# A change to a kernel

A Trainium2 kernel in raw Bass. Each change is traced through the code before it is run; then its result is given, and at the end why.

## The inputs

From the reference program:

~~~python
kernel_name = 'mk_early_fusion_embed_d1_tok_img768_r4_dbb2b8'
~~~

The reference program's inputs, by name, type and shape:

~~~text
x: float32 [32, 3, 84, 84]
x_txt: int32 [32, 128]
L0_tok_conv_w: float32 [192, 3, 16, 16]
L0_tok_conv_b: float32 [192]
L0_tok_wq: float32 [192, 192]
L0_tok_bq: float32 [192]
L0_tok_wk: float32 [192, 192]
L0_tok_bk: float32 [192]
L0_tok_wv: float32 [192, 192]
L0_tok_bv: float32 [192]
L0_tok_wo: float32 [192, 192]
L0_tok_bo: float32 [192]
L0_txt_quantum_params: float32 [8000, 3, 6, 2]
L0_txt_post_w: float32 [192, 6]
L0_txt_post_b: float32 [192]
L0_attn_w_qkv: float32 [192, 2304]
L0_attn_b_qkv: float32 [2304]
L0_attn_w_out: float32 [768, 192]
L0_attn_b_out: float32 [192]
L0_ffn_gate_w: float32 [192, 16]
L0_ffn_gate_b: float32 [16]
L0_ffn_bias: float32 [16]
L0_ffn_Wu: float32 [16, 192, 128]
L0_ffn_bu: float32 [16, 128]
L0_ffn_Wg: float32 [16, 192, 128]
L0_ffn_bg: float32 [16, 128]
L0_ffn_Wd: float32 [16, 128, 192]
L0_ffn_bd: float32 [16, 192]
L0_ffn_sWu: float32 [192, 128]
L0_ffn_sbu: float32 [128]
L0_ffn_sWg: float32 [192, 128]
L0_ffn_sbg: float32 [128]
L0_ffn_sWd: float32 [128, 192]
L0_ffn_sbd: float32 [192]
~~~

## The kernel

This version passes the check below. Parts that the changes do not touch are left out, as marked.

~~~python
from contextlib import ExitStack
import numpy as np
import concourse.bass as bass
from concourse import mybir
F32 = mybir.dt.float32
F32R = mybir.dt.float32r
BF16 = mybir.dt.bfloat16
I32 = mybir.dt.int32
U32 = mybir.dt.uint32
ALU = mybir.AluOpType
ACT = mybir.ActivationFunctionType
AX = mybir.AxisListType
ENG = mybir.EngineType
P = 128
NB = 32
BB = 4
TURNS = NB // BB
TXT = 128
IMG = 25
SLOT = 32
SEQ = TXT + IMG
SPAN = TXT + SLOT
TILES = BB + 1
D = 192
DB = D - P
PIX = 768
KP = PIX // P
HEADS, HD = 12, 16
HT = HEADS // 4
VD = HD + 1
QK = 768
KQ = QK // P
E, HID = 16, 128
ES = E + 1
G = 8
NQ = 6
FFPAD = TILES * P
STATES = 6
TWO_PI = 6.283185
CHUNKS = ((0, 8), (8, 16), (16, 32))
EARLY = 8
ROUND = 12582912.0
BIG = 3.0e38
SENTINEL, PICKED = -3.2e38, 3.2e38
EPS = 1e-5
RSQRT_MAGIC = float(0x5f1ffff9)
ROOT_SCALE = 0.375
ROOT_B = 0.703952253 * ROOT_SCALE
ROOT_A = 2.38924456 * ROOT_B
C1, S1, CP1, SP1, C2, S2, CP2, SP2, C3, S3 = [NQ * i for i in range(10)]
NTRIG = NQ * 10
GROUPS = 1
GT = TURNS // GROUPS
TPG = GT * TILES
TOPK = 4
GTOK = GT * BB * SEQ
CAP = GTOK + P
DUMMY = E * CAP
TRASH = DUMMY + P
XROWS = TRASH + GT * P * TOPK
BLOCKS = (GTOK * TOPK - E) // P + E
PAIRS = BLOCKS // 2
MAXDUM = 16
assert BLOCKS == 2 * PAIRS and BLOCKS - GTOK * TOPK // P <= MAXDUM
WCOL = P + 2 * DB
ROW = WCOL + 2 * E
NTOK = TURNS * TILES * P
YTRASH = NTOK * TOPK
YROWS = YTRASH + GROUPS * 2 * E * P
SLOTS_X, SLOTS_Y, SLOTS_T = 8, 4, 8
WA_H, WA_L, WB, WD_H, WD_L, WCOLS = 0, 256, 512, 768, 960, 1152
STAGE_COLS = 960
STAGES = 2
K_IOTA, K_VALID, K_TOK, K_PAD, K_BLK, K_MASK, K_END = np.cumsum([0, E, TILES, TILES, GT * TOPK, 2, BB]).tolist()
def order():
    image = {0: 0.00, 1: 1.34, 2: 2.34, 3: 4.28, 4: 5.49, 5: 6.72, "evT": 7.34, 6: 7.52, "embA": 8.34, "embB": 9.00, 7: 8.42, 8: 9.97, 9: 10.45}
    attend = {0: 11.59, 1: 12.69, 2: 13.58, 3: 16.11, 4: 17.07, 5: 17.78, "5b": 19.62, 6: 20.58, 7: 21.32, 8: 21.71}
    route = {0: 23.54, 1: 24.24, 2: 25.53, "2b": 26.26, 3: 27.93, 4: 29.61, 5: 31.77, 6: 32.79, 7: 32.82}
    weights = {0: 2.81, 1: 4.49, 2: 5.23, 3: 11.53}
    steps = [(10 * t + at, stage, i, t) for t in range(TURNS)
             for stage, ats in (("image", image), ("attend", attend), ("route", route), ("weights", weights)) for i, at in ats.items()]
    return [s[1:] for s in sorted(steps)]
ORDER = order()
def passed(step, at):
    return sum(s[:2] == step for s in ORDER[:ORDER.index(at)])
SHARED_LAST = 6
SEQUENCE = [(kind, g, i) for g in range(GROUPS)
            for kind, i0, i1 in (("shared", 0, TPG // 2 - SHARED_LAST), ("expert", 0, PAIRS), ("shared", TPG // 2 - SHARED_LAST, TPG // 2))
            for i in range(i0, i1)]
NPAIR = len(SEQUENCE)
LOADS = [sum(1 if SEQUENCE[p][0] == "shared" else 2 for p in range(q % SLOTS_X, q + 1, SLOTS_X)) for q in range(NPAIR)]
TILE_LOADS = [sum(1 if m % TILES < BB else BB for m in range(k % SLOTS_T, k + 1, SLOTS_T)) for k in range(TURNS * TILES)]
EXPERTS = [sum(s[0] == "expert" for s in SEQUENCE[:q]) for q in range(NPAIR + 1)]
FIRST_SUM = TPG // 2 + PAIRS + 6
EARLY_SUMS = (GROUPS - 1) * TPG
BT = 4
assert GROUPS == 1
def lane(turn):
    return turn // GT * 2 + turn % 2
def nth(turn):
    return turn % GT // 2 + 1
class Chain:
    def __init__(self, eng, sem):
        self.eng, self.sem, self.n = eng, sem, 0
    def mark(self, ins):
        self.n += 1
        ins.then_inc(self.sem, 1)
    def wait(self):
        self.eng.wait_ge(self.sem, self.n)
    def link(self, ins):
        self.mark(ins)
        self.wait()
def early_fusion(nc, patches, tokens, conv_w, conv_b, wq, wk, wv, wo, tok_const, params, post_w,
# ... lines 114 to 116 left out
    with ctx:
        def sb(name, shape, dt=F32):
            return ctx.enter_context(nc.sbuf_tensor(name, shape, dt))
        def sem(name):
            return ctx.enter_context(nc.semaphore(name))
        bank = [ctx.enter_context(nc.psum_tensor(f"bank{i}", [P, 512], F32)) for i in range(8)]
        c0, c1, c2, a0, a1, a2, r0, r1 = bank
        xs = [nc.dram_tensor(f"xs{g}", (XROWS, ROW), F32, kind="Internal").ap() for g in range(GROUPS)]
        xd = nc.dram_tensor("xd", (NTOK, WCOL), F32, kind="Internal").ap()
        bugd = nc.dram_tensor("bugd", (2, ES, 2 * HID), F32, kind="Internal").ap()
        ytok = nc.dram_tensor("ytok", (YROWS, D), F32, kind="Internal").ap()
        p0 = ExitStack()
        def sb0(name, shape):
            return p0.enter_context(nc.sbuf_tensor(name, shape, F32))
        trig = sb0("trig", [P, NTRIG, NB])
        tables_of = []
        for i, (t0, t1) in enumerate(CHUNKS):
            n = t1 - t0
            shapes = dict(Mt=(6, NQ), AT=(3, NQ), AM=(6, NQ), PZ=(4,), TL=(4,), E01=(4,), E11=(4,), W4=(8, 4), PS=(2, 2, 2), PD=(2, 2, 2),
                          T1=(2, 2, 2), T2=(2, 2, 2), T3=(2, 2, 2), RR=(2, 2, 2), HH=(2, 2, 2), QX=(2,), QY=(2,), QZ=(2,), AA=(3, 3),
                          SM=(8,), ZV=(NQ,), XV=(NQ,), LS=(NQ, STATES, 4), KT=(NQ, 2, 4), TS=(STATES, 2, 4))
            tables_of.append({name: sb0(f"{name}_{i}", [P, *shape, n]) for name, shape in shapes.items()})
        p0.close()
        wx = sb("wx", [P, ES, WCOLS], F32R)
        ident = sb("ident", [P, P])
        bug = sb("bug", [P, 2 * HID], F32R)
        bdn = sb("bdn", [P, D])
        wkeep = sb("wkeep", [P, TURNS * TILES, ES])
        table = [sb(f"table{g}", [P, 4], I32) for g in range(GROUPS)]
        starts = [sb(f"starts{g}", [P, E], I32) for g in range(GROUPS)]
# ... lines 147 to 150 left out
        def sb1(name, shape, dt=F32):
            return p1.enter_context(nc.sbuf_tensor(name, shape, dt))
# ... lines 153 to 155 left out
        KB = DB + 1 + 2 * BB
# ... lines 157 to 161 left out
        MA, MB = sb1("MA", [P, D + 1]), sb1("MB", [DB + 1, D + 1])
        OA, OB = sb1("OA", [P, D]), sb1("OB", [DB + 1, D])
# ... lines 164 to 225 left out
        XT, UG, Y, AT_ = bank[0:2], bank[2:4], bank[4:6], bank[6:8]
        xr = sb("xr", [P, SLOTS_X, 2, ROW])
        hl_h, hl_l = sb("hl_h", [P, 2, 4 * P], F32R), sb("hl_l", [P, 2, 4 * P], F32R)
        wb2 = sb("wb2", [DB + 2, ES, 2 * HID], F32R)
        wt = sb("wt", [ES, 2, BT * P])
        glu, act_t = sb("glu", [P, 2, 2, HID]), sb("act_t", [P, 2, 2, HID])
        a_h, a_l = sb("a_h", [P, 2, 2 * P], F32R), sb("a_l", [P, 2, 2 * P], F32R)
        ysb = sb("ysb", [P, SLOTS_Y, 2, D])
        yidx = sb("yidx", [P, SLOTS_Y, 2], I32)
        yt = sb("yt", [P, SLOTS_T, TOPK, D])
        ot = sb("ot", [P, SLOTS_T, D])
        h2f = h2[:, :, :].rearrange("p t d -> p (t d)")
        stage = [h2f[:, (TURNS - 2) * TILES * D + i * STAGE_COLS:(TURNS - 2) * TILES * D + (i + 1) * STAGE_COLS] for i in range(STAGES)]
        BIGW = KQ * (D + 1)
        wbig = [h2f[:, i * 7 * D:i * 7 * D + BIGW] for i in range(2)]
        bias_raw = h2f[:, 17 * D:17 * D + 2 * HID]
        par_early = x2A[:, 0:EARLY * 36].rearrange("p (t k) -> p t k", t=EARLY)
        round_early = x2B[:, 0:EARLY * NTRIG]
        par_late = rowbuf[0][:, :, :].rearrange("p t d -> p (t d)")[:, 0:(NB - EARLY) * 36].rearrange("p (t k) -> p t k", t=NB - EARLY)
        round_late = rowbuf[1][:, :, :].rearrange("p t d -> p (t d)")[:, 0:(NB - EARLY) * NTRIG]
        names = """tokens_in patches_in conv_in proj_in ident_in loads_big txt_in gate_in consts_in init_out0 init_out1 bias_in
            stage0_in stage1_in stage_high stage_free mm_big products_ready
            par_first_in par_in angles_first angles_late trig_first trig_late ev_ready consts_ready pool_setup pool_own dve_own act_own
            conv_done t_ready tproj_done qT_ready v_ready kdiag_ready iscore_done iprob_sub iprob_exp iprobT_done iprobT_act
            ipv_done io_ready ioT_done io_act iout_done evT_done evT_ready embA_done embB_done h_ready
            nmr_ready xn_act xn_dve xT_done xT_act xT_dve y_done y_act y_dve ascore_done nbias_ready prob_ready pimg_ready
            pT_done pT_act pT_dve z_done z_act z_dve aout_done h2_ready nmr2_ready x2n_act x2n_dve dup_ready bug_ready bug_out wb_in wb_experts_in wkeepT_done wkeepT_ready bias_done xd_out0 xd_out1 xd_out2 xd_out3 xd_out4
            xd_out5 xd_out6 xd_out7
            x2_done x2_act x2_dve gate_done lsub_ready lexp_ready keep_ready order_ready ksum_ready pos_done slot_ready rank_ready
            scattered0 scattered1 scattered2 scattered3 cnt_done table_ready
            xr_in0 xr_in1 xr_in2 xr_in3 xr_in4 xr_in5 xr_in6 xr_in7 xt_done high_ready low_ready lowB_ready ug_done sl_ready act_ready at_done ah_ready al_ready dn_done y0_ready y1_ready
            yidx_ready y_out0 y_out1 y_out2 y_out3 yt_clear yt_in0 yt_in1 yt_in2 yt_in3 yt_in4 yt_in5 yt_in6 yt_in7 h2_added sum_ready
            out_stored0 out_stored1 out_stored2 out_stored3 out_stored4 out_stored5 out_stored6 out_stored7""".split()
        S = {n: sem(n) for n in names}
        def at(eng, name, count):
            if count > 0:
                eng.wait_ge(S[name], count)
        block = ctx.enter_context(nc.Block())
        def chunks(width):
            step = STAGE_COLS // width
            return [(e, min(ES, e + step)) for e in range(0, ES, step)]
        UG_CHUNKS, WD_CHUNKS = chunks(HID), chunks(D)
        staged = [(kind, e0, e1) for kind in ("uA", "gA", "uB", "gB") for e0, e1 in UG_CHUNKS] \
            + [("d", e0, e1) for e0, e1 in WD_CHUNKS]
        def piece(step, turn):
            i = 4 * (turn - 3) + step - 3
            return i if 0 <= i < len(staged) else None
        def weights_of(kind, e0, e1):
            if kind == "d":
                return wx[:, e0:e1, WD_H:WD_H + D], wx[:, e0:e1, WD_L:WD_L + D]
            c = HID if kind[0] == "g" else 0
            if kind[1] == "A":
                return wx[:, e0:e1, WA_H + c:WA_H + c + HID], wx[:, e0:e1, WA_L + c:WA_L + c + HID]
            both = wx[:, e0:e1, WB + c:WB + c + HID]
            return both, wx[DB:P, e0:e1, WB + c:WB + c + HID]
        def run(eng, image, attend, route, weights=None):
            for stage_, step, turn in ORDER:
                if stage_ != "weights":
                    (image if stage_ == "image" else attend if stage_ == "attend" else route)(step, turn)
                elif weights and piece(step, turn) is not None:
                    weights(piece(step, turn))
        def counts_bank(turn):
            return c2 if turn < TURNS - 1 else r1
        def tile_of(turn, t):
            return turn * TILES + t
        def circuit_consts(eng, own, chunk):
            T = tables_of[chunk]
            Mt, LS, TL, HH = (T[n] for n in ("Mt", "LS", "TL", "HH"))
            own.mark(eng.memset(Mt[:, 2, :, :], 1.0))
            own.mark(eng.memset(LS[:, 0, :, :, :], 0.0))
            own.mark(eng.memset(TL[:, 3, :], 1.0))
            own.mark(eng.memset(HH[:, :, :, :, :], 0.0))
# ... lines 298 to 311 left out
        def circuit(eng, own, chunk):
            T = tables_of[chunk]
            Mt, AT, AM, PZ, TL, E01, E11, W4, PS, PD, T1, T2, T3, RR, HH, QX, QY, QZ, AA, SM, ZV, XV, LS, KT, TS = T.values()
            def tt(out_, a, b, op):
                own.mark(eng.tensor_tensor(out_, a, b, op))
            def cp(out_, a):
                own.mark(eng.tensor_copy(out_, a))
# ... lines 319 to 323 left out
            X, Y, Z, X_, NY = (Mt[:, r, :, :] for r in (0, 1, 3, 4, 5))
            AX, AY, AZ = (AT[:, r, :, :] for r in range(3))
# ... lines 326 to 384 left out
            def transfer(j):
                tt(TS[:, :, :, :, :].rearrange("p v b s t -> p v b (s t)"),
                   KT[:, j, :, :, :].rearrange("p b s t -> p b (s t)").unsqueeze(1).to_broadcast([P, STATES, 2, 4 * n]),
                   LS[:, j - 1, :, :, :].rearrange("p v s t -> p v (s t)").unsqueeze(2).to_broadcast([P, STATES, 2, 4 * n]), mul)
            def gather_states(j):
                for q in range(2):
                    o = LS[:, j, :, 1:3, :] if q == 0 else LS[:, j, :, 0:4:3, :]
                    tt(o, TS[:, :, :, q, :], TS[:, :, :, 2 + q, :], add)
# ... lines 393 to 486 left out
        def _(sp):
            def load(dst, src, name):
                sp.dma_start(dst, src).then_inc(S[name], 16)
            def load_stage(i):
                kind, e0, e1 = staged[i]
                at(sp, "stage_free", i - STAGES + 1)
                src, width = {"uA": (wuA_in, HID), "gA": (wgA_in, HID), "uB": (wuB_in, HID), "gB": (wgB_in, HID),
                              "d": (wd, D)}[kind]
                load(stage[i % STAGES][:, 0:(e1 - e0) * width], src[:, e0 * width:e1 * width], f"stage{i % STAGES}_in")
# ... lines 496 to 525 left out
            def image_(s, turn):
                if s == 1 and turn + 1 < TURNS:
                    sp.wait_ge(S["conv_done"], turn + 1)
                    load(patch_sb[:, :, :], patches[turn + 1], "patches_in")
            def attend(s, turn):
                if s == 8:
                    sp.wait_ge(S["dup_ready"], turn + 1)
                    sp.dma_start(xd[turn * TILES * P:(turn + 1) * TILES * P, :].rearrange("(t p) c -> p t c", p=P),
                                 rowbuf[turn % 2][:, :, 0:WCOL]).then_inc(S[f"xd_out{turn}"], 16)
            def init_rows(g):
                sp.wait_ge(S["table_ready"], 2 * (g + 1))
                for e0 in range(0, E, 4):
                    _, rows = nc.values_load_multi_w_load_instructions(starts[g][0:1, e0:e0 + 4], engines=[ENG.SP],
                                                                       min_val=0, max_val=DUMMY - P)
                    for r in rows:
                        sp.dma_start(xs[g][bass.ds(r, P), :], init_in[g, 0]).then_inc(S[f"init_out{g}"], 16)
            def route(s, turn):
                return
            def weights(i):
                if i == 0:
                    sp.wait_ge(S["bug_ready"], 1)
                    for k in range(2):
                        sp.dma_start(bugd[k], bug[k * SLOT:k * SLOT + ES, :].bitcast(F32)).then_inc(S["bug_out"], 16)
                if i + STAGES < len(staged):
                    load_stage(i + STAGES)
            def image(s, turn):
                image_(s, turn)
                if s == 7 and turn == 2:
                    sp.wait_ge(S["ev_ready"], TURNS)
                    for i in range(STAGES):
                        load_stage(i)
            run(sp, image, attend, route, weights)
            def low_weights(e0, e1, name):
                load(wb2[0:DB, e0:e1, :].bitcast(F32), wx[0:DB, e0:e1, WB:WB + 2 * HID].bitcast(F32), name)
            def load_pair(q):
                kind, g, i = SEQUENCE[q]
                m = q - SLOTS_X
                if q == 0:
                    sp.wait_ge(S["aout_done"], TILES * TURNS)
                    sp.wait_ge(S["x2n_act"], 3 * TURNS)
                    sp.wait_ge(S["x2n_dve"], 2 * TURNS)
                    sp.wait_ge(S["bug_out"], 32)
                    load(wb2[DB:DB + 2, :, :].bitcast(F32), bugd, "wb_in")
# ... lines 569 to 574 left out
                if kind == "shared":
                    for turn in sorted({(g * TPG + 2 * i + j) // TILES for j in range(2)}):
                        sp.wait_ge(S[f"xd_out{turn}"], 16)
                    t0 = (g * TPG + 2 * i) * P
                    sp.dma_start(dst[:, :, 0:WCOL], xd[t0:t0 + 2 * P, :].rearrange("(j p) c -> p j c", p=P)).then_inc(S[f"xr_in{q % SLOTS_X}"], 16)
                    return
                if i == 0:
                    sp.wait_ge(S["table_ready"], 2 * (g + 1))
                    for k in range(2):
                        sp.wait_ge(S[f"scattered{2 * g + k}"], 16 * TPG * TOPK // 2)
                    sp.wait_ge(S[f"init_out{g}"], 16 * (1 + E))
                _, regs = nc.values_load_multi_w_load_instructions(table[g][i:i + 1, 0:4], engines=[ENG.SP],
                                                                   min_val=0, max_val=DUMMY)
                for j in range(2):
                    sp.dma_start(dst[:, j, :], xs[g][bass.ds(regs[2 + j], P), :]).then_inc(S[f"xr_in{q % SLOTS_X}"], 16)
            loads_t = [0]
            def load_tile(k):
                g, t = k // TPG, k % TILES
                for slot in range(SLOTS_Y):
                    sp.wait_ge(S[f"y_out{slot}"], 32 * len(range(slot, PAIRS * (g + 1), SLOTS_Y)))
                sp.wait_ge(S["yt_clear"], 1)
                at(sp, "sum_ready", (k - SLOTS_T) // 2 + 1)
                dst = yt[:, k % SLOTS_T, :, :].rearrange("p r d -> p (r d)")
                src = ytok[k * P * TOPK:(k + 1) * P * TOPK, :].rearrange("(p r) d -> p (r d)", r=TOPK)
                if t < BB:
                    sp.dma_start(dst, src).then_inc(S[f"yt_in{k % SLOTS_T}"], 16)
                else:
                    for j in range(BB):
                        rows = slice(j * SLOT, j * SLOT + IMG)
                        sp.dma_start(dst[rows], src[rows]).then_inc(S[f"yt_in{k % SLOTS_T}"], 16)
            for q in range(NPAIR):
                kind, g, i = SEQUENCE[q]
                if q == SLOTS_X:
                    init_rows(g)
                load_pair(q)
                if q == 3:
                    low_weights(0, E, "wb_experts_in")
                k = q - FIRST_SUM
                if 0 <= k < EARLY_SUMS:
                    load_tile(k)
            for k in range(EARLY_SUMS, TURNS * TILES):
                load_tile(k)
            for slot in range(SLOTS_T):
                sp.wait_ge(S[f"out_stored{slot}"], 16 * TILE_LOADS[TURNS * TILES - SLOTS_T + slot])
        @block.gpsimd
        def _(pool):
            def gather(par, t0, t1, name):
                for t in range(t0, t1):
                    pool.indirect_dma_start(out=par[:, t - t0, :], out_offset=None, in_=params,
                                            in_offset=bass.IndirectOffsetOnAxis(ap=idx_sb[:, t:t + 1].bitcast(U32), axis=0))\
                        .then_inc(S[name], 16)
            own = Chain(pool, S["pool_own"])
            def tt(out_, a, b, op):
                own.mark(pool.tensor_tensor(out_, a, b, op))
            pool.wait_ge(S["tokens_in"], 16)
            gather(par_early, 0, EARLY, "par_first_in")
            for buf in (kdiag[:, :, :, :], pimg[:, :, :], kpad[0][:, :, 0:8], kpad[1][:, :, 0:8], kpad[2][:, :, 0:8],
                        kpad[3][:, :, 0:8], scan[0][:, 0:8], scan[1][:, 0:8], gsum[:, :, G:G + 4], sbias[:, :, E:E + 4]):
                pool.memset(buf, SENTINEL if buf.shape[-1] == 4 else 0.0).then_inc(S["pool_setup"], 1)
            for buf in (ev[:, :, NQ:NQ + 1], wkeep[:, :, E:ES]):
                pool.memset(buf, 1.0).then_inc(S["pool_setup"], 1)
# ... lines 636 to 649 left out
            def image(s, turn):
                return
            def attend(s, turn):
                return
            def route(s, turn):
                if s == 5:
                    pool.wait_ge(S["keep_ready"], turn + 1)
                    src = kpad[2 * (turn % 2)]
                    for n, shift in enumerate((1, 2, 4)):
# ... lines 659 to 661 left out
                        src = dst
                    pool.tensor_tensor(kpad[3][:, :, 8:], src[:, :, 8:], src[:, :, 0:E], ALU.add).then_inc(S["rank_ready"], 1)
                    own.mark(pool.tensor_scalar(tokb[:, :], kc[:, K_TOK:K_PAD], float(turn * TILES * P * TOPK), None, ALU.add))
                    own.wait()
                    pool.wait_ge(S["rank_ready"], turn + 1)
                    if turn >= 2:
                        pool.wait_ge(S[f"scattered{lane(turn - 2)}"], 16 * TILES * TOPK * nth(turn - 2))
                    pool.tensor_tensor(rowbuf[turn % 2][:, :, WCOL + 1:ROW:2], kpad[3][:, :, 8:],
                                       tokb[:, :].unsqueeze(2).to_broadcast([P, TILES, E]), ALU.add).then_inc(S["order_ready"], 1)
                if s == 7:
# ... lines 672 to 674 left out
                    for t in range(TILES):
                        for r in range(TOPK):
                            pool.indirect_dma_start(
                                out=xs[turn // GT], in_=rowbuf[turn % 2][:, t, :], in_offset=None,
                                out_offset=bass.IndirectOffsetOnAxis(ap=slot_i[turn % 2][:, t, r:r + 1].bitcast(U32), axis=0))\
                                .then_inc(S[f"scattered{lane(turn)}"], 16)
            run(pool, image, attend, route)
            pool.wait_ge(S["aout_done"], TILES * TURNS)
            pool.wait_ge(S["x2n_act"], 3 * TURNS)
            pool.wait_ge(S["x2n_dve"], 2 * TURNS)
            for turn in range(TURNS):
                pool.wait_ge(S[f"xd_out{turn}"], 16)
            for k in range(2 * GROUPS):
                pool.wait_ge(S[f"scattered{k}"], 16 * TPG * TOPK // 2)
            pool.memset(yt[:, :, :, :], 0.0).then_inc(S["yt_clear"], 1)
            def scatter(q):
                kind, g, i = SEQUENCE[q]
                if kind == "shared":
                    return
                n = EXPERTS[q]
                pool.wait_ge(S["yidx_ready"], 2 * (n + 1))
                for j, name in enumerate(("y0_ready", "y1_ready")):
                    pool.wait_ge(S[name], q + 1)
                    pool.indirect_dma_start(
                        out=ytok, in_=ysb[:, n % SLOTS_Y, j, :], in_offset=None,
                        out_offset=bass.IndirectOffsetOnAxis(ap=yidx[:, n % SLOTS_Y, j:j + 1].bitcast(U32), axis=0))\
                        .then_inc(S[f"y_out{n % SLOTS_Y}"], 16)
            for q in range(NPAIR):
                scatter(q)
            pool.wait_ge(S["y0_ready"], NPAIR)
            pool.wait_ge(S["y1_ready"], NPAIR)
            for k in range(0, TURNS * TILES, 2):
                for j in range(2):
                    pool.wait_ge(S[f"yt_in{(k + j) % SLOTS_T}"], 16 * TILE_LOADS[k + j])
                last = yt[:, k % SLOTS_T:k % SLOTS_T + 2, TOPK - 1, :]
                pool.tensor_tensor(last, last, h2[:, k:k + 2, :], ALU.add).then_inc(S["h2_added"], 1)
        @block.scalar
        def _(act):
            def copy(dst, src, name):
                nc.scalar.copy(dst, src).then_inc(S[name], 1)
            def sines(dst, src, raw, done):
                act.wait_ge(S[raw], 1)
                nc.scalar.activation(dst, src.rearrange("p (a t) -> p a t", t=dst.shape[2]), ACT.Sin, scale=TWO_PI)\
                  .then_inc(S[done], 1)
# ... lines 719 to 721 left out
            by_image = lambda ap: ap.rearrange("p (b q) -> p b q", b=BB)
            def normalize(dst, src, stat, tiles, done):
                for t in tiles:
                    nc.scalar.activation(dst[t], src[t], ACT.Identity, bias=stat["nmr"][:, t:t + 1], scale=stat["rstd"][:, t:t + 1])\
                      .then_inc(S[done], 1)
# ... lines 727 to 758 left out
            def attend(s, turn):
# ... lines 760 to 793 left out
                if s == 8:
                    act.wait_ge(S["nmr2_ready"], turn + 1)
                    if turn >= 2:
                        act.wait_ge(S[f"scattered{lane(turn - 2)}"], 16 * TILES * TOPK * nth(turn - 2))
                        act.wait_ge(S[f"xd_out{turn - 2}"], 16)
                    normalize([rowbuf[turn % 2][:, t, 0:D] for t in range(TILES)],
                              [h2[:, tile_of(turn, t), :] for t in range(TILES)], ln[1], range(3), "x2n_act")
                    act.wait_ge(S["x2n_act"], 3 * (turn + 1))
                    act.wait_ge(S["x2n_dve"], 2 * (turn + 1))
                    buf = rowbuf[turn % 2]
                    copy(buf[:, :, P + DB:WCOL], buf[:, :, P:P + DB], "dup_ready")
            def route(s, turn):
                if s == 0:
                    act.wait_ge(S["x2_done"], 2 * turn + 1)
                    copy(x2A[:, 0:BB * TXT], r0[:, :], "x2_act")
                    copy(x2B[0:DB + 1, 0:BB * TXT], r1[0:DB + 1, :], "x2_act")
                if s == "2b":
                    act.wait_ge(S["lsub_ready"], turn + 1)
                    nc.scalar.activation(lg[:, :, :], lg[:, :, :], ACT.Exp).then_inc(S["lexp_ready"], 1)
            def weights(i):
                kind, e0, e1 = staged[i]
                if i == 0:
                    act.wait_ge(S["bias_in"], 32)
                    copy(bug[:, :], bias_raw, "stage_high")
                act.wait_ge(S[f"stage{i % STAGES}_in"], 16 * (i // STAGES + 1))
                width = D if kind == "d" else HID
                copy(weights_of(kind, e0, e1)[0], stage[i % STAGES][:, 0:(e1 - e0) * width].rearrange("p (e d) -> p e d", d=width),
                     "stage_high")
            run(act, image, attend, route, weights)
            def split_high(q):
                if q >= NPAIR:
                    return
                act.wait_ge(S["xt_done"], q + 1)
                at(act, "ug_done", q - 1)
                copy(hl_h[:, q % 2, :], XT[q % 2][:, :], "high_ready")
            def gate_act(q):
                act.wait_ge(S["ug_done"], q + 1)
                at(act, "act_ready", q - 1)
                nc.scalar.activation(glu[:, q % 2, :, :], UG[q % 2][:, :].rearrange("p (j n) -> p j n", j=2)[:, :, 0:HID], ACT.Silu)\
                  .then_inc(S["sl_ready"], 1)
            def act_high(q):
                act.wait_ge(S["at_done"], q + 1)
                at(act, "dn_done", 2 * (q - 1))
                copy(a_h[:, q % 2, :], AT_[q % 2][:, 0:2 * P], "ah_ready")
            def weigh(q):
                kind, g, i = SEQUENCE[q]
                if kind == "shared":
                    return
                n = EXPERTS[q]
                _, regs = nc.values_load_multi_w_load_instructions(
                    table[g][i:i + 1, 0:4], engines=[ENG.Activation], min_val=0, max_val=E - 1,
                    skip_runtime_bounds_check_because="the table's first two numbers are kept within the experts when it is made")
                act.wait_ge(S["dn_done"], 2 * q + 1)
                at(act, f"y_out{n % SLOTS_Y}", 32 * (n // SLOTS_Y))
                w = xr[:, q % SLOTS_X, 0, WCOL:ROW].rearrange("p (e k) -> p e k", k=2)[:, bass.ds(regs[0], 1), 0]
                nc.scalar.activation(ysb[:, n % SLOTS_Y, 0, :], Y[0][:, 0:D], ACT.Copy, scale=w).then_inc(S["y0_ready"], 1)
            def store_tile(k):
                turn, t = k // TILES, k % TILES
                act.wait_ge(S["sum_ready"], k // 2 + 1)
                if t < BB:
                    act.dma_start(out[turn * BB + t, IMG:SEQ, :], ot[:, k % SLOTS_T, :]).then_inc(S[f"out_stored{k % SLOTS_T}"], 16)
                else:
                    for j in range(BB):
                        act.dma_start(out[turn * BB + j, 0:IMG, :], ot[j * SLOT:j * SLOT + IMG, k % SLOTS_T, :])\
                            .then_inc(S[f"out_stored{k % SLOTS_T}"], 16)
            split_high(0)
            for q in range(NPAIR + 2):
                split_high(q + 1)
                if q < NPAIR:
                    gate_act(q)
                if 1 <= q <= NPAIR:
# ... lines 865 to 870 left out
            def token_weights(n):
                if n >= TURNS * TILES // BT:
                    return
                act.wait_ge(S["wkeepT_done"], n + 1)
                at(act, "bias_done", 2 * (n - 1))
                copy(wt[:, n % 2, :], AT_[n % 2][0:ES, :], "wkeepT_ready")
# ... lines 877 to 883 left out
        def _(dve):
            v = nc.vector
            own = Chain(dve, S["dve_own"])
            def copy(dst, src, name):
                v.tensor_copy(dst, src).then_inc(S[name], 1)
            def carry_wait():
                own.mark(v.memset(spare[:, :], 0.0))
            def ln_stats(src, stat, t):
                own.mark(v.bn_stats(stat["stats"][:, t, :], src))
            def ln_finish(stat, done):
# ... lines 894 to 910 left out
                v.scalar_tensor_tensor(out=stat["nmr"][:, :], in0=mv[:, :, 0], scalar=-1.0, in1=rstd[:, :],
                                       op0=ALU.mult, op1=ALU.mult).then_inc(S[done], 1)
            def normalize(dst, src, stat, tiles, done):
                for t in tiles:
                    v.tensor_scalar(dst[t], src[t], stat["mv"][:, t, 0:1], stat["rstd"][:, t:t + 1],
                                    ALU.subtract, ALU.mult).then_inc(S[done], 1)
# ... lines 917 to 935 left out
            def products(first):
                if first:
                    dve.wait_ge(S["mm_big"], 2)
                    v.tensor_copy(MA[:, :], a0[:, 0:D + 1]).then_inc(S["products_ready"], 1)
                    v.tensor_copy(MB[:, :], a1[0:DB + 1, 0:D + 1]).then_inc(S["products_ready"], 1)
                    return
                dve.wait_ge(S["mm_big"], 4)
                v.tensor_copy(OA[:, :], r0[:, 0:D]).then_inc(S["products_ready"], 1)
                own.link(v.tensor_copy(OB[:, :], r1[0:DB + 1, 0:D]))
                v.tensor_tensor(OB[DB:DB + 1, :], OB[DB:DB + 1, :], bo_sb[DB:DB + 1, :], ALU.add).then_inc(S["products_ready"], 1)
            def image(s, turn):
# ... lines 947 to 949 left out
                if s == 0:
                    if turn == 0:
                        dve.wait_ge(S["conv_in"], 48)
                    dve.wait_ge(S["conv_done"], turn + 1)
                    v.tensor_scalar(tA[:, :], c0[:, 0:P], conv_bA[:, 0:1], None, ALU.add).then_inc(S["t_ready"], 1)
# ... lines 955 to 1052 left out
                              [h2[:, tile_of(turn, t), :] for t in range(TILES)], ln[1], (3, 4), "x2n_dve")
            def route(s, turn):
# ... lines 1055 to 1096 left out
                if s == 6:
# ... lines 1098 to 1101 left out
                    if turn >= 2:
                        dve.wait_ge(S[f"scattered{lane(turn - 2)}"], 16 * TILES * TOPK * nth(turn - 2))
                    own.link(v.tensor_tensor(slotv[:, :, :], counts_bank(turn)[:, 0:TILES * E].rearrange("p (t e) -> p t e", t=TILES),
                                             kc[:, K_IOTA:K_VALID].unsqueeze(1).to_broadcast([P, TILES, E]), ALU.add))
# ... lines 1106 to 1111 left out
                    own.link(v.tensor_tensor(top8[:, BB, 0:TOPK], top8[:, BB, 0:TOPK], pads, ALU.add))
                    v.tensor_scalar(slot_i[turn % 2][:, :, :], top8[:, :, 0:TOPK], -1.0, None, ALU.add).then_inc(S["slot_ready"], 1)
                if s == 7 and turn % GT == GT - 1:
                    tables(turn // GT)
            def tables(g):
# ... lines 1117 to 1139 left out
                own.wait()
                v.tensor_tensor(table[g][:, 0:2], t2[0], t2[4], ALU.add).then_inc(S["table_ready"], 1)
                v.scalar_tensor_tensor(out=table[g][:, 2:4], in0=t2[0], scalar=float(CAP), in1=t2[5],
                                       op0=ALU.mult, op1=ALU.add).then_inc(S["table_ready"], 1)
            def weights(i):
                kind, e0, e1 = staged[i]
                if i == 0:
                    dve.wait_ge(S["stage_high"], 1)
                    dve.wait_ge(S["bias_in"], 32)
                    low = slice(SLOT, 2 * SLOT)
                    v.tensor_tensor(bug[low, :], bias_raw[low, :], bug[low, :].bitcast(F32), ALU.subtract).then_inc(S["bug_ready"], 1)
# ... lines 1151 to 1159 left out
            def split_low(q):
                if q >= NPAIR:
                    return
                dve.wait_ge(S["high_ready"], q + 1)
                at(dve, "ug_done", q - 1)
                if q == 0:
                    own.link(v.memset(hl_l[DB:DB + 2, :, 2 * P:4 * P].bitcast(F32), 1.0))
                for part, done in ((np.s_[:, 0:2 * P], "low_ready"), (np.s_[0:DB, 2 * P:4 * P], "lowB_ready")):
                    rows, cols = part
                    v.tensor_tensor(hl_l[rows, q % 2, cols], XT[q % 2][rows, cols], hl_h[rows, q % 2, cols].bitcast(F32), ALU.subtract)\
                     .then_inc(S[done], 1)
            def gated(q):
                dve.wait_ge(S["sl_ready"], q + 1)
                at(dve, "at_done", q - 1)
                v.tensor_tensor(act_t[:, q % 2, :, :], UG[q % 2][:, :].rearrange("p (j n) -> p j n", j=2)[:, :, HID:2 * HID],
                                glu[:, q % 2, :, :], ALU.mult).then_inc(S["act_ready"], 1)
            def act_low(q):
                dve.wait_ge(S["ah_ready"], q + 1)
                at(dve, "dn_done", 2 * (q - 1))
                v.tensor_tensor(a_l[:, q % 2, :], AT_[q % 2][:, 0:2 * P], a_h[:, q % 2, :].bitcast(F32), ALU.subtract).then_inc(S["al_ready"], 1)
            def weigh(q):
# ... lines 1181 to 1192 left out
                for j in range(2):
                    where = xr[:, q % SLOTS_X, j, WCOL:ROW].rearrange("p (e k) -> p e k", k=2)
                    v.tensor_copy(yidx[:, n % SLOTS_Y, j:j + 1], where[:, bass.ds(regs[j], 1), 1]).then_inc(S["yidx_ready"], 1)
                dve.wait_ge(S["dn_done"], 2 * q + 2)
                w = xr[:, q % SLOTS_X, 1, WCOL:ROW].rearrange("p (e k) -> p e k", k=2)[:, bass.ds(regs[1], 1), 0]
                v.tensor_scalar(ysb[:, n % SLOTS_Y, 1, :], Y[1][:, 0:D], w, None, ALU.mult).then_inc(S["y1_ready"], 1)
            def add_up(k):
                dve.wait_ge(S["h2_added"], k // 2 + 1)
                if k >= SLOTS_T:
                    for j in range(2):
                        dve.wait_ge(S[f"out_stored{(k + j) % SLOTS_T}"], 16 * TILE_LOADS[k + j - SLOTS_T])
                two = slice(k % SLOTS_T, k % SLOTS_T + 2)
                rows, o = yt[:, two, :, :], ot[:, two, :]
                own.link(v.tensor_tensor(rows[:, :, 0:2, :], rows[:, :, 0:2, :], rows[:, :, 2:4, :], ALU.add))
                own.link(v.tensor_tensor(o, rows[:, :, 0, :], rows[:, :, 1, :], ALU.add))
                dve.wait_ge(S["bias_done"], k // 2 + 1)
                b = bank[(k // 2) % 6][:, 0:2 * D].rearrange("p (j d) -> p j d", j=2)
                v.tensor_tensor(o, o, b, ALU.add).then_inc(S["sum_ready"], 1)
            split_low(0)
            for q in range(NPAIR + 2):
# ... lines 1213 to 1225 left out
        def _(pe):
            mm = nc.tensor.matmul
            def tr(dst, src):
                return nc.tensor.transpose(dst, src, ident[:, :])
            def big_products(first):
                x, y = (a0, a1) if first else (r0, r1)
                w1 = D + 1 if first else D
                pe.wait_ge(S["loads_big"], 48 if first else 80)
                l = wbig[0].rearrange("p (k n) -> p k n", k=KQ)
                r = wbig[1][:, 0:KQ * w1].rearrange("p (k n) -> p k n", k=KQ)
                for b, lo, hi in ((x, 0, P), (y, P, D + 1)):
                    for k in range(KQ):
                        ins = mm(b[0:hi - lo, 0:w1], l[:, k, lo:hi], r[:, k, :], start=(k == 0), stop=(k == KQ - 1))
                    ins.then_inc(S["mm_big"], 1)
            def image(s, turn):
                if s == 0:
                    pe.wait_ge(S["conv_in"], 48)
                    pe.wait_ge(S["patches_in"], 16 * (turn + 1))
                    at(pe, "h_ready", 3 * turn)
                    for c, lo, hi in ((0, 0, P), (P, P, D)):
# ... lines 1246 to 1248 left out
                if s == 1:
                    pe.wait_ge(S["proj_in"], 16 * 7)
                    pe.wait_ge(S["t_ready"], 2 * (turn + 1))
                    for b, wa, wb in ((c2, wkA, wkB), (c1, wqA, wqB)):
# ... lines 1253 to 1267 left out
                if s == 2:
# ... lines 1269 to 1276 left out
                    if turn == 0:
                        big_products(False)
                        pe.wait_ge(S["ident_in"], 16)
                        pe.wait_ge(S["txt_in"], 64)
                if s == 4:
                    pe.wait_ge(S["v_ready"], 4 * turn + 4)
# ... lines 1283 to 1431 left out
            def turn_rows(q):
                if q >= NPAIR:
                    return
                pe.wait_ge(S[f"xr_in{q % SLOTS_X}"], 16 * LOADS[q])
                at(pe, "lowB_ready", q - 1)
                for j in range(2):
                    tr(XT[q % 2][:, j * P:(j + 1) * P], xr[:, q % SLOTS_X, j, 0:P])
                    ins = tr(XT[q % 2][:, (2 + j) * P:(3 + j) * P], xr[:, q % SLOTS_X, j, P:2 * P])
                ins.then_inc(S["xt_done"], 1)
            def weights_at(q):
                kind, g, i = SEQUENCE[q]
                if kind == "shared":
                    return [lambda a, b: wx[:, E, a:b]] * 2, [wb2[:, E, :]] * 2
                _, regs = nc.values_load_multi_w_load_instructions(
                    table[g][i:i + 1, 0:4], engines=[ENG.PE], min_val=0, max_val=E - 1,
                    skip_runtime_bounds_check_because="the table's first two numbers are kept within the experts when it is made")
                part = lambda r: lambda a, b: wx[:, bass.ds(r, 1), a:b].rearrange("p e n -> p (e n)")
                return [part(regs[j]) for j in range(2)], [wb2[:, bass.ds(regs[j], 1), :].rearrange("p e n -> p (e n)") for j in range(2)]
            def up_gate(q, w, w2):
# ... lines 1451 to 1458 left out
                for j in range(2):
                    o = UG[q % 2][:, j * 2 * HID:(j + 1) * 2 * HID]
                    A, B = slice(j * P, (j + 1) * P), slice((2 + j) * P, (3 + j) * P)
# ... lines 1462 to 1469 left out
            def turn_act(q):
                pe.wait_ge(S["act_ready"], q + 1)
                at(pe, "al_ready", q - 1)
                for j in range(2):
                    ins = tr(AT_[q % 2][:, j * P:(j + 1) * P], act_t[:, q % 2, j, :])
                ins.then_inc(S["at_done"], 1)
            def down(q, w, w2):
                pe.wait_ge(S["ah_ready"], q + 1)
                pe.wait_ge(S["al_ready"], q + 1)
                for j, name in enumerate(("y0_ready", "y1_ready")):
                    at(pe, name, q)
                    o, c = Y[j][:, 0:D], slice(j * P, (j + 1) * P)
                    mm(o, a_h[:, q % 2, c], w[j](WD_H, WD_L), start=True, stop=False)
                    mm(o, a_l[:, q % 2, c], w[j](WD_H, WD_L), start=False, stop=False)
                    mm(o, a_h[:, q % 2, c], w[j](WD_L, WCOLS), start=False, stop=True).then_inc(S["dn_done"], 1)
# ... lines 1485 to 1496 left out
            def turn_weights(n):
                if n >= TURNS * TILES // BT:
                    return
                at(pe, "wkeepT_ready", n - 1)
                for t in range(BT):
                    ins = tr(AT_[n % 2][0:ES, t * P:(t + 1) * P], wkeep[:, n * BT + t, :])
                ins.then_inc(S["wkeepT_done"], 1)
# ... lines 1504 to 1515 left out
_ORDER = ["patches", "tokens", "conv_w", "conv_b", "wq", "wk", "wv", "wo", "tok_const", "params", "post_w",
          "wq_big", "wk_big", "wv_big", "wout_big", "bout_big", "gate_w", "gate_b", "bias",
          "wuA_in", "wuB_in", "wgA_in", "wgB_in", "wd", "bias2", "consts", "tri_in", "init_in", "ident_in"]
def kernel(**inputs):
# ... lines 1520 to 1523 left out
    def stack(w, b):
        return np.concatenate([w, b[None]], 0)
# ... lines 1526 to 1529 left out
    def heads(w, b, extra_row):
        full = stack(w.T, b).reshape(D + 1, HEADS, HD)
        out = np.zeros((D + 1 + 2 * BB, HEADS, 32), f)
        out[:D + 1, :, :HD] = full
        for i in range(BB):
            out[D + 1 + extra_row + i, :, HD + i] = 1.0
        return out.reshape(D + 1 + 2 * BB, HT * P)
# ... lines 1537 to 1542 left out
    def rows(w, n):
        return np.ascontiguousarray(w.reshape(n, P, -1).transpose(1, 0, 2).reshape(P, -1))
    qkv, bqkv = a["L0_attn_w_qkv"], a["L0_attn_b_qkv"]
    big = [rows(stack(qkv[:, i * QK:(i + 1) * QK], bqkv[i * QK:(i + 1) * QK]).T, KQ) for i in range(3)]
    def experts(w, shared):
        return np.concatenate([w, shared[None]], 0)
    wu, wg, wd = (experts(a[f"L0_ffn_W{n}"], a[f"L0_ffn_sW{n}"]) for n in "ugd")
    bu, bg, bd = (experts(a[f"L0_ffn_b{n}"], a[f"L0_ffn_sb{n}"]) for n in "ugd")
    def by_block(w):
        rows_ = w.transpose(1, 0, 2).reshape(D, ES * HID)
        return rows_[:P], np.concatenate([rows_[P:], rows_[P:]], 0)
# ... lines 1554 to 1599 left out
    for name in _ORDER:
        arr = np.ascontiguousarray(arrays[name])
        feed[f"in_{name}_dram"] = arr
        args.append(nc.dram_tensor(f"in_{name}_dram", arr.shape, mybir.dt.from_np(arr.dtype), kind="ExternalInput").ap())
    args.append(nc.dram_tensor("out_0_dram", (NB, SEQ, D), F32, kind="ExternalOutput").ap())
# ... lines 1605 to 1608 left out
~~~

## The check

Each version is built for the chip and then run in the instruction-level simulator with its race detector on. The run must end, and the outputs must be finite and agree with the reference within bounds. A version can fail by a data race, a semaphore race, a deadlock, NaN or inf, wrong values, a read of memory that it has not written, or a refusal by the build. The simulator fills memory that was never written with NaN and refuses most reads of bytes that still belong to an earlier tile. The race detector takes semaphore waits and drains, with what follows from them, as order. Queue order serves between TensorE's matmuls and transposes, except in the row-tile case below; on another engine it does not order a compute instruction's write after an earlier compute instruction's read, whatever the distance. It also counts as data races, when nothing orders them, two engines on one PSUM bank and 32-partition quadrant, reads included; two matmuls from different row tiles of one tiling mode into one bank and quadrant; and two Pool instructions in which different Q7 cores both read or both write the same 16 partitions, the cores being counted from each operand's start partition. A wait on an engine's compute instruction covers its earlier compute instructions. Most reads of SBUF or PSUM bytes last written under another tensor's name are refused, padding included.

## Change 1, to the kernel above

~~~diff
--- before.py
+++ after.py
@@ -67,7 +67,8 @@
 NTOK = TURNS * TILES * P
 YTRASH = NTOK * TOPK
 YROWS = YTRASH + GROUPS * 2 * E * P
-SLOTS_X, SLOTS_Y, SLOTS_T = 8, 4, 8
+SLOTS_X, SLOTS_Y, SLOTS_T = 8, 4, 20
+SLOTS_T2 = SLOTS_T // 2
 WA_H, WA_L, WB, WD_H, WD_L, WCOLS = 0, 256, 512, 768, 960, 1152
 STAGE_COLS = 960
 STAGES = 2
@@ -89,7 +90,8 @@
             for i in range(i0, i1)]
 NPAIR = len(SEQUENCE)
 LOADS = [sum(1 if SEQUENCE[p][0] == "shared" else 2 for p in range(q % SLOTS_X, q + 1, SLOTS_X)) for q in range(NPAIR)]
-TILE_LOADS = [sum(1 if m % TILES < BB else BB for m in range(k % SLOTS_T, k + 1, SLOTS_T)) for k in range(TURNS * TILES)]
+TILE_LOADS = [sum(1 if m % TILES < BB else BB for p in range(k // 2 % SLOTS_T2, k // 2 + 1, SLOTS_T2) for m in (2 * p, 2 * p + 1))
+              for k in range(TURNS * TILES)]
 EXPERTS = [sum(s[0] == "expert" for s in SEQUENCE[:q]) for q in range(NPAIR + 1)]
 FIRST_SUM = TPG // 2 + PAIRS + 6
 EARLY_SUMS = (GROUPS - 1) * TPG
@@ -137,6 +139,10 @@
                           SM=(8,), ZV=(NQ,), XV=(NQ,), LS=(NQ, STATES, 4), KT=(NQ, 2, 4), TS=(STATES, 2, 4))
             tables_of.append({name: sb0(f"{name}_{i}", [P, *shape, n]) for name, shape in shapes.items()})
         p0.close()
+        p2 = ExitStack()
+        yt = p2.enter_context(nc.sbuf_tensor("yt", [P, SLOTS_T, TOPK, D], F32))
+        p2.close()
+        assert SLOTS_T * TOPK * D <= E * WCOLS and SLOTS_T % TILES == 0
         wx = sb("wx", [P, ES, WCOLS], F32R)
         ident = sb("ident", [P, P])
         bug = sb("bug", [P, 2 * HID], F32R)
@@ -232,7 +238,6 @@
         a_h, a_l = sb("a_h", [P, 2, 2 * P], F32R), sb("a_l", [P, 2, 2 * P], F32R)
         ysb = sb("ysb", [P, SLOTS_Y, 2, D])
         yidx = sb("yidx", [P, SLOTS_Y, 2], I32)
-        yt = sb("yt", [P, SLOTS_T, TOPK, D])
         ot = sb("ot", [P, SLOTS_T, D])
         h2f = h2[:, :, :].rearrange("p t d -> p (t d)")
         stage = [h2f[:, (TURNS - 2) * TILES * D + i * STAGE_COLS:(TURNS - 2) * TILES * D + (i + 1) * STAGE_COLS] for i in range(STAGES)]
@@ -243,7 +248,7 @@
         round_early = x2B[:, 0:EARLY * NTRIG]
         par_late = rowbuf[0][:, :, :].rearrange("p t d -> p (t d)")[:, 0:(NB - EARLY) * 36].rearrange("p (t k) -> p t k", t=NB - EARLY)
         round_late = rowbuf[1][:, :, :].rearrange("p t d -> p (t d)")[:, 0:(NB - EARLY) * NTRIG]
-        names = """tokens_in patches_in conv_in proj_in ident_in loads_big txt_in gate_in consts_in init_out0 init_out1 bias_in
+        names = """tokens_in patches_in conv_in proj_in ident_in loads_big txt_in gate_in consts_in init_out0 bias_in
             stage0_in stage1_in stage_high stage_free mm_big products_ready
             par_first_in par_in angles_first angles_late trig_first trig_late ev_ready consts_ready pool_setup pool_own dve_own act_own
             conv_done t_ready tproj_done qT_ready v_ready kdiag_ready iscore_done iprob_sub iprob_exp iprobT_done iprobT_act
@@ -252,10 +257,10 @@
             pT_done pT_act pT_dve z_done z_act z_dve aout_done h2_ready nmr2_ready x2n_act x2n_dve dup_ready bug_ready bug_out wb_in wb_experts_in wkeepT_done wkeepT_ready bias_done xd_out0 xd_out1 xd_out2 xd_out3 xd_out4
             xd_out5 xd_out6 xd_out7
             x2_done x2_act x2_dve gate_done lsub_ready lexp_ready keep_ready order_ready ksum_ready pos_done slot_ready rank_ready
-            scattered0 scattered1 scattered2 scattered3 cnt_done table_ready
+            scattered0 scattered1 cnt_done table_ready
             xr_in0 xr_in1 xr_in2 xr_in3 xr_in4 xr_in5 xr_in6 xr_in7 xt_done high_ready low_ready lowB_ready ug_done sl_ready act_ready at_done ah_ready al_ready dn_done y0_ready y1_ready
-            yidx_ready y_out0 y_out1 y_out2 y_out3 yt_clear yt_in0 yt_in1 yt_in2 yt_in3 yt_in4 yt_in5 yt_in6 yt_in7 h2_added sum_ready
-            out_stored0 out_stored1 out_stored2 out_stored3 out_stored4 out_stored5 out_stored6 out_stored7""".split()
+            yidx_ready y_out0 y_out1 y_out2 y_out3 yt_clear h2_added sum_ready
+            """.split() + [f"{n}{i}" for n in ("yt_in", "out_stored") for i in range(SLOTS_T2)]
         S = {n: sem(n) for n in names}
         def at(eng, name, count):
             if count > 0:
@@ -592,16 +597,16 @@
                 g, t = k // TPG, k % TILES
                 for slot in range(SLOTS_Y):
                     sp.wait_ge(S[f"y_out{slot}"], 32 * len(range(slot, PAIRS * (g + 1), SLOTS_Y)))
-                sp.wait_ge(S["yt_clear"], 1)
                 at(sp, "sum_ready", (k - SLOTS_T) // 2 + 1)
                 dst = yt[:, k % SLOTS_T, :, :].rearrange("p r d -> p (r d)")
                 src = ytok[k * P * TOPK:(k + 1) * P * TOPK, :].rearrange("(p r) d -> p (r d)", r=TOPK)
                 if t < BB:
-                    sp.dma_start(dst, src).then_inc(S[f"yt_in{k % SLOTS_T}"], 16)
+                    sp.dma_start(dst, src).then_inc(S[f"yt_in{k // 2 % SLOTS_T2}"], 16)
                 else:
+                    sp.wait_ge(S["yt_clear"], 1)
                     for j in range(BB):
                         rows = slice(j * SLOT, j * SLOT + IMG)
-                        sp.dma_start(dst[rows], src[rows]).then_inc(S[f"yt_in{k % SLOTS_T}"], 16)
+                        sp.dma_start(dst[rows], src[rows]).then_inc(S[f"yt_in{k // 2 % SLOTS_T2}"], 16)
             for q in range(NPAIR):
                 kind, g, i = SEQUENCE[q]
                 if q == SLOTS_X:
@@ -614,8 +619,8 @@
                     load_tile(k)
             for k in range(EARLY_SUMS, TURNS * TILES):
                 load_tile(k)
-            for slot in range(SLOTS_T):
-                sp.wait_ge(S[f"out_stored{slot}"], 16 * TILE_LOADS[TURNS * TILES - SLOTS_T + slot])
+            for k in range(TURNS * TILES - SLOTS_T, TURNS * TILES, 2):
+                sp.wait_ge(S[f"out_stored{k // 2 % SLOTS_T2}"], 16 * TILE_LOADS[k])
         @block.gpsimd
         def _(pool):
             def gather(par, t0, t1, name):
@@ -679,14 +684,6 @@
                                 out_offset=bass.IndirectOffsetOnAxis(ap=slot_i[turn % 2][:, t, r:r + 1].bitcast(U32), axis=0))\
                                 .then_inc(S[f"scattered{lane(turn)}"], 16)
             run(pool, image, attend, route)
-            pool.wait_ge(S["aout_done"], TILES * TURNS)
-            pool.wait_ge(S["x2n_act"], 3 * TURNS)
-            pool.wait_ge(S["x2n_dve"], 2 * TURNS)
-            for turn in range(TURNS):
-                pool.wait_ge(S[f"xd_out{turn}"], 16)
-            for k in range(2 * GROUPS):
-                pool.wait_ge(S[f"scattered{k}"], 16 * TPG * TOPK // 2)
-            pool.memset(yt[:, :, :, :], 0.0).then_inc(S["yt_clear"], 1)
             def scatter(q):
                 kind, g, i = SEQUENCE[q]
                 if kind == "shared":
@@ -701,11 +698,11 @@
                         .then_inc(S[f"y_out{n % SLOTS_Y}"], 16)
             for q in range(NPAIR):
                 scatter(q)
+            pool.memset(yt[:, BB:SLOTS_T:TILES, :, :], 0.0).then_inc(S["yt_clear"], 1)
             pool.wait_ge(S["y0_ready"], NPAIR)
             pool.wait_ge(S["y1_ready"], NPAIR)
             for k in range(0, TURNS * TILES, 2):
-                for j in range(2):
-                    pool.wait_ge(S[f"yt_in{(k + j) % SLOTS_T}"], 16 * TILE_LOADS[k + j])
+                pool.wait_ge(S[f"yt_in{k // 2 % SLOTS_T2}"], 16 * TILE_LOADS[k])
                 last = yt[:, k % SLOTS_T:k % SLOTS_T + 2, TOPK - 1, :]
                 pool.tensor_tensor(last, last, h2[:, k:k + 2, :], ALU.add).then_inc(S["h2_added"], 1)
         @block.scalar
@@ -851,11 +848,11 @@
                 turn, t = k // TILES, k % TILES
                 act.wait_ge(S["sum_ready"], k // 2 + 1)
                 if t < BB:
-                    act.dma_start(out[turn * BB + t, IMG:SEQ, :], ot[:, k % SLOTS_T, :]).then_inc(S[f"out_stored{k % SLOTS_T}"], 16)
+                    act.dma_start(out[turn * BB + t, IMG:SEQ, :], ot[:, k % SLOTS_T, :]).then_inc(S[f"out_stored{k // 2 % SLOTS_T2}"], 16)
                 else:
                     for j in range(BB):
                         act.dma_start(out[turn * BB + j, 0:IMG, :], ot[j * SLOT:j * SLOT + IMG, k % SLOTS_T, :])\
-                            .then_inc(S[f"out_stored{k % SLOTS_T}"], 16)
+                            .then_inc(S[f"out_stored{k // 2 % SLOTS_T2}"], 16)
             split_high(0)
             for q in range(NPAIR + 2):
                 split_high(q + 1)
@@ -1199,8 +1196,7 @@
             def add_up(k):
                 dve.wait_ge(S["h2_added"], k // 2 + 1)
                 if k >= SLOTS_T:
-                    for j in range(2):
-                        dve.wait_ge(S[f"out_stored{(k + j) % SLOTS_T}"], 16 * TILE_LOADS[k + j - SLOTS_T])
+                    dve.wait_ge(S[f"out_stored{k // 2 % SLOTS_T2}"], 16 * TILE_LOADS[k - SLOTS_T])
                 two = slice(k % SLOTS_T, k % SLOTS_T + 2)
                 rows, o = yt[:, two, :, :], ot[:, two, :]
                 own.link(v.tensor_tensor(rows[:, :, 0:2, :], rows[:, :, 0:2, :], rows[:, :, 2:4, :], ALU.add))
~~~

### Trace

**Step 1, the diff.**
- `SLOTS_T` goes 8 → 20 and `SLOTS_T2` = 10 is new.
- `TILE_LOADS` counts by pairs of tiles.
- `yt` moves to a closed `ExitStack` just before `wx`, so it shares bytes with `wx`. Its old allocation goes, and `ot` grows to 20 slots.
- Names: `init_out1`, `scattered2` and `scattered3` go; `yt_in` and `out_stored` become ten each.
- SP `load_tile`: only image tiles wait on `yt_clear`, and semaphores are per pair. The last SP wait is per pair.
- Pool: the waits before the memset go. The memset moves behind the scatters and covers slots 4, 9, 14, 19. There is one `yt_in` wait per pair.
- ACT `store_tile` and DVE `add_up` use per-pair `out_stored`.

**Step 2, space and overlay.** `yt` takes 20·4·192 = 15360 floats, 61440 bytes per partition. `wx` takes 17·1152·4 = 78336 bytes. Both follow `p0.close()`, and `p2.close()` returns the bytes, so both start at one base. The shared expert's row begins at float 16·1152 = 18432, above 15360. At the tail, `yt` gives back 8·4·192·4 = 24576 bytes and `ot` gains 12·192·4 = 9216. The total falls by 15360 bytes, so no space problem arises.

**Step 3, can a `yt` write hit weights that are still needed?** The DMA writers sit behind `sp.wait_ge(S[f"y_out{slot}"], 32 * len(range(slot, PAIRS * (g + 1), SLOTS_Y)))` for all four slots, that is, every expert scatter has landed. Each scatter followed `y0_ready` and `y1_ready` at q+1. For expert pairs those follow `dn_done` at 2q+1 and 2q+2, placed on the last matmul of each half. A wait on a PE instruction covers earlier ones, so `up_gate` and `down` of all expert pairs have finished reading.

The six shared pairs at the end read `wx[:, E, a:b]`, floats from 18432 up, which `yt` does not reach. Their second weights come from `wb2`. Those bytes were last written under the name `wx`, so the name rule holds too.

`low_weights(0, E, ...)` is a DMA that reads `wx[0:DB, 0:E, WB:...]` at q = 3. Its consumer wait on `wb_experts_in` lies in `up_gate`, which is partly left out. Expert pairs read `wb2`, so the wait belongs before the first of them, and from there the chain above covers it.

**Step 4, the Pool memset.** `pool.memset(yt[:, BB:SLOTS_T:TILES, :, :], 0.0)` has no wait of its own now. The `scatter` loop before it executed `pool.wait_ge(S[name], q + 1)` for the last expert pair. The Pool sequencer is in order, so the memset starts after the last expert matmuls. Slot 19 ends at float 15360, still below row E. The operand is [P, 4, 4, 192] fp32 in SBUF with step 5, a legal Pool write. The t < BB DMAs that no longer wait on `yt_clear` go to slots with k%20%5 < 4; the memset touches only 4, 9, 14, 19. No byte is shared.

**Step 5, are image slots always the same?** 20 is a multiple of 5, so k = 4, 9, 14, 19 and 24, 29, 34, 39 land on slots 4, 9, 14, 19. Their DMA writes rows 0–24 of each 32, after `sp.wait_ge(S["yt_clear"], 1)`; the memset supplies rows 25–31. In the second round those padding rows hold the first round's sums, written under the name `yt`; `store_tile` stores `rows` of valid tokens only (`0:IMG`), so their values never reach `out`. Text slots are written whole by the DMA before any read.

**Step 6, `yt_in` counts.** Pair 0 (tiles 0, 1): 2 loads, wait 32. Pair 2 (tiles 4, 5): 4+1 = 5, wait 80. Pair 12 (tiles 24, 25) on semaphore 2: 5+5 = 10, wait 160. Pair 19 (38, 39) on semaphore 9: pair 9 gives 1+4, total 10, wait 160. Several DMAs share one semaphore, against which the Trainium skill's DMA page warns for partial counts. Here the wait takes the full sum. Could round two add early? Load k = 20 needs `sum_ready` ≥ 1, k = 29 needs 9//2+1 = 5, k = 39 needs 10. Each follows `add_up` of the pair, which follows `h2_added`, which follows Pool's `yt_in` wait. For k = 18 and 19 the count is 0 or lower, so no wait. No different increments can meet a wait.

**Step 7, reuse of `yt` and `ot`.** The same `sum_ready` wait orders the round-two DMA after DVE's reads of the slot, which are linked before the last add, and after Pool's add through `h2_added`. `add_up(20)` waits on `out_stored0` ≥ 16·TILE_LOADS[0] = 32; tiles 0 and 1 each store once. `add_up(24)` waits on `out_stored2` ≥ 80, four image stores plus one. The second-round stores need a later `sum_ready`, so they cannot fill the count. SP's last loop takes k = 20, 22, …, 38, all ten semaphores at their totals.

**Step 8, the removed waits.** They guarded the old `yt` over early-phase bytes; `ot` now lies there. DVE writes `ot` after `h2_added`, hence after `y0_ready` and `y1_ready` at `NPAIR`. SP's `load_pair` waits on `aout_done`, `x2n_act` and `x2n_dve` at q = 0, on `xd_out` of every turn through the shared pairs (tiles 0–39), and on `scattered0` and `scattered1` at the first expert. All loads pass through PE to those counts, so the removed orderings follow. DVE's own early reads are ordered by its round trips, such as `low_ready` to PE and `ug_done` back. Pool's early reads precede its `h2_added`.

**Step 9, deadlock.** The memset depends on scatters only, and those depend on `load_pair`, which SP issues before any `load_tile`. `load_tile(4)` therefore gets `yt_clear`. Round two depends on `sum_ready` from round one, which needs no later load. The stores wait on sums already made. The calling loops of `store_tile` and `add_up` are left out, and the diff does not alter them.

**Step 10, names and semaphores.** `lane(turn)` with GT = 8 gives 0 or 1; `2 * g + k` gives 0 or 1; `init_out{g}` gives 0. The removed names have no printed user. The list counts 155 names against 154 before. That is below the 256 hardware semaphores that the Trainium skill's overview gives; the number the builder keeps for itself is not printed. One more name is a small exposure.

**Step 11, weighing.** No fault was found. The riskiest new access is the early `yt` DMA and memset over `wx` while the last shared pairs still run. The assertion `SLOTS_T * TOPK * D <= E * WCOLS` together with the `y_out` waits closes it. What remains open is the hidden code and the semaphore budget. The forecast is that the version passes.

Verdict before the run: it passes the check (chance of passing: 84 in 100).

### Result

The version passed the check.

## Why change 1 passed

A near version read memory that it had not written, or went out of bounds:

~~~text
RuntimeError: Attempt to read data for sbuf tensor yt (id: 82) accessed memory that's potentially conflicting with
  - wx (line 121, 
~~~

From that version to this one:

~~~diff
--- before.py
+++ after.py
@@ -143,5 +143,5 @@
         yt = p2.enter_context(nc.sbuf_tensor("yt", [P, SLOTS_T, TOPK, D], F32))
         p2.close()
-        assert SLOTS_T * TOPK * D <= E * WCOLS
+        assert SLOTS_T * TOPK * D <= E * WCOLS and SLOTS_T % TILES == 0
         wx = sb("wx", [P, ES, WCOLS], F32R)
         ident = sb("ident", [P, P])
@@ -260,5 +260,5 @@
             scattered0 scattered1 cnt_done table_ready
             xr_in0 xr_in1 xr_in2 xr_in3 xr_in4 xr_in5 xr_in6 xr_in7 xt_done high_ready low_ready lowB_ready ug_done sl_ready act_ready at_done ah_ready al_ready dn_done y0_ready y1_ready
-            yidx_ready y_out0 y_out1 y_out2 y_out3 h2_added sum_ready
+            yidx_ready y_out0 y_out1 y_out2 y_out3 yt_clear h2_added sum_ready
             """.split() + [f"{n}{i}" for n in ("yt_in", "out_stored") for i in range(SLOTS_T2)]
         S = {n: sem(n) for n in names}
@@ -604,4 +604,5 @@
                     sp.dma_start(dst, src).then_inc(S[f"yt_in{k // 2 % SLOTS_T2}"], 16)
                 else:
+                    sp.wait_ge(S["yt_clear"], 1)
                     for j in range(BB):
                         rows = slice(j * SLOT, j * SLOT + IMG)
@@ -698,4 +699,5 @@
             for q in range(NPAIR):
                 scatter(q)
+            pool.memset(yt[:, BB:SLOTS_T:TILES, :, :], 0.0).then_inc(S["yt_clear"], 1)
             pool.wait_ge(S["y0_ready"], NPAIR)
             pool.wait_ge(S["y1_ready"], NPAIR)
~~~

The risky place is the padding of the image tiles once `yt` lies over `wx`. An image load fills only `rows = slice(j * SLOT, j * SLOT + IMG)`, 25 rows of each 32, while Pool's `tensor_tensor(last, last, h2[:, k:k + 2, :], ALU.add)` and `add_up` read all 128 partitions. Rows 25–31 of slots 4, 9, 14 and 19 would otherwise hold bytes last written under the name `wx`.

The line that keeps it right is `pool.memset(yt[:, BB:SLOTS_T:TILES, :, :], 0.0).then_inc(S["yt_clear"], 1)`, with `sp.wait_ge(S["yt_clear"], 1)` before the image loads. `SLOTS_T % TILES == 0` (20 = 4·5) keeps image tiles on those four slots in both rounds.

The near version lacks that memset and that wait. Its message, a read of `yt` conflicting with `wx`, fits exactly these padding rows; it names no instruction, so Pool's add is the likely reader. The deciding rule, from the check, refuses most reads of bytes last written under another tensor's name, padding included.

The overlay itself is safe in time: all `y_out` waits follow the last expert matmuls, and the shared expert's weights begin at float 18432, above 15360.

On a chip. No chip run of this version is shown, and a pass in the simulator leaves that open.

The trace in hindsight. Steps 4 and 5 decided it: the memset supplies rows 25–31, and image tiles stay on slots 4, 9, 14, 19.

Step 10 counts the names correctly: 155 against 154 before. The diff removes `init_out1`, `scattered2` and `scattered3`, and per-tile `yt_in` and `out_stored` go from 8 + 8 to 10 + 10: net plus one. The pass settles the budget doubt.

Step 11 is loose in "the `y_out` waits closes it": those SP waits hold only the DMAs, while the memset is held by the scatter loop's `y0_ready` and `y1_ready` waits, as Step 4 says. It also leaves the padding, closed by the memset, out of its weighing.

Steps 3 and 8 rested partly on left-out `up_gate` and `load_pair` lines. Steps 6 and 7 recount correctly: 32, 80, 160.

To carry over. When a buffer is moved over bytes that another tensor wrote, check that every row read, padding included, is first written under the new name, and that the slot count keeps partly loaded tiles on the cleared slots.
